# A change to a kernel

A Trainium2 kernel in raw Bass. Each change is traced through the code before it is run; then its result is given, and at the end why.

## The inputs

From the reference program:

~~~python
kernel_name = 'mk_perceiver_d1_seqx_r2_53ed5f'
~~~

The reference program's inputs, by name, type and shape:

~~~text
x: float32 [8, 64, 512]
ctx_1024: float32 [8, 1601, 512]
L0_xattn_Wq: float32 [512, 512]
L0_xattn_bq: float32 [512]
L0_xattn_Wk: float32 [512, 512]
L0_xattn_bk: float32 [512]
L0_xattn_Wv: float32 [512, 512]
L0_xattn_bv: float32 [512]
L0_xattn_Wo: float32 [512, 512]
L0_xattn_bo: float32 [512]
L0_attn_Wl: float32 [512, 512]
L0_attn_Wr: float32 [512, 512]
L0_attn_att_l: float32 [1, 64]
L0_attn_att_r: float32 [1, 64]
L0_attn_Wf: float32 [512, 512]
L0_attn_ln_gamma: float32 [512]
L0_attn_ln_beta: float32 [512]
L0_ffn_router_w: float32 [8, 512]
L0_ffn_router_b: float32 [8]
L0_ffn_w1: float32 [8, 4096, 512]
L0_ffn_b1: float32 [8, 4096]
L0_ffn_w2: float32 [8, 512, 2048]
L0_ffn_b2: float32 [8, 512]
~~~

## The kernel

This version passes the check below. Parts that the changes do not touch are left out, as marked.

~~~python
import concourse.bass as bass
from concourse import mybir
from contextlib import ExitStack
F32 = mybir.dt.float32
I32 = mybir.dt.int32
U32 = mybir.dt.uint32
ALU = mybir.AluOpType
ACT = mybir.ActivationFunctionType
AX = mybir.AxisListType
P = 128
B, S, D = 8, 64, 512
KEYS = 1601
TOK = B * S
T = TOK // P
KD = D // P
JF = KEYS // P
REST = KEYS - JF * P
J = JF + 1
H, HD = 8, 64
E, FF = 8, 2048
M2 = FF // P
W = 64
CH_MAX = 2 * TOK // W + E
PAIRS = B // 2
NC = (KEYS + 511) // 512
NCOLS = [min(512, KEYS - n * 512) for n in range(NC)]
PIECES = 4
SCALE = 1.0 / float(D / 16) ** 0.5
EPS = 1e-5
LOWEST = -3.0e38
class Order:
    def __init__(self, eng, sem, base=0):
        self.eng, self.sem, self.base, self.n = eng, sem, base, 0
    def step(self, ins):
        self.n += 1
        ins.then_inc(self.sem, 1)
        return self.n
    def settle(self, n=None):
        self.eng.wait_ge(self.sem, self.base + (self.n if n is None else n))
    def link(self, ins):
        self.step(ins)
        self.settle()
def perceiver_layer(nc, x, ctx_in, ctxT_in_, wq, bq, wk, bk, wv, bv, wo, bo, wl, wr, att_l, att_r, wf, gamma, beta,
                    rw, rb, w1, b1, w2, b2, out):
    es = ExitStack()
    def sem(name):
        return es.enter_context(nc.semaphore(name))
# ... lines 48 to 54 stand in the diff
        base_i = es.enter_context(nc.sbuf_tensor("base_i", [P, E + 1], I32))
        dest_i = es.enter_context(nc.sbuf_tensor("dest_i", [P, 2, T], I32))
        rows_in = nc.dram_tensor("rows_in", [(CH_MAX + 2) * W, D], F32, kind="Internal").ap()
        rows_out = nc.dram_tensor("rows_out", [(CH_MAX + 2) * W, D], F32, kind="Internal").ap()
        def area(start, *shape):
# ... lines 60 to 66 stand in the diff
            names = "abcd"[:len(shape)]
            return v.rearrange(f"p ({' '.join(names)}) -> p {' '.join(names)}",
                               **dict(zip(names[1:], shape[1:])))
        W1A, W2A, W1B = 0, NW1, NW1 + NW2
        w1buf = [area(W1A, PIECES, 2, KD, 512), area(W1B, PIECES, 2, KD, 512)]
        w2buf = area(W2A, M2, D)
        NT = 2 * KD * KEYS
# ... lines 74 to 141 stand in the diff
        cnt, chs, basef = take(E), take(E), take(E + 1)
        cmp7, cmp9 = take(E, 7), take(E + 1, E)
        endC = at
        at = shared
        b1_s = [take(PIECES, 512) for _ in range(2)]
        cols = take(D)
        b2_s = [cols[0:W, :], take(D)[0:W, :]]
        yrow = cols[W:P, :]
        xg = take(D)[0:W, :]
        xgT = take(KD, W)
        glu = [xn[:, 2, :], take(512)]
# ... lines 153 to 189 stand in the diff
        zero_ok, filled = sem("zero_ok"), sem("filled")
        scattered = sem("scattered")
        w1_in = [[sem(f"w1_in{i}_{n}") for n in range(PIECES)] for i in range(2)]
        w2_in = [sem(f"w2_in{n}") for n in range(2)]
        bias_in = [sem(f"bias_in{i}") for i in range(2)]
# ... lines 195 to 200 left out
        passed = {e.engine: sem(f"passed_{n}") for n, e in (("pe", nc.tensor), ("pool", nc.gpsimd), ("dve", nc.vector))}
        block = es.enter_context(nc.Block())
        def hold(eng, sem_, value):
            eng.wait_ge(sem_, value)
            eng.sem_inc(passed[eng.engine], 1)
        def chunk_range(eng, e):
            lo = eng.value_load(base_i[0:1, bass.ds(e, 1)], min_val=0, max_val=CH_MAX - 1)
            hi = eng.value_load(base_i[0:1, bass.ds(e + 1, 1)], min_val=1, max_val=CH_MAX)
            return lo, hi
# ... lines 210 to 216 stand in the diff
                o_ = n * 2 * KD * 512
                w_ = 2 * KD * NCOLS[n]
                sp.dma_start(ctxT[n].rearrange("p a k c -> p (a k c)"),
                             ctxT_in_[bass.ds(i, 1), :, o_:o_ + w_].rearrange("o p c -> (o p) c")).then_inc(ctxT_in[n], 16)
            def load_rows(i):
                for a_ in range(2):
                    rows = ctx_in[bass.ds(i * 2 + a_, 1), :, :].rearrange("o k d -> (o k) d")
                    sp.dma_start(ctx[a_][:, 0:JF, :],
                                 rows[0:JF * P, :].rearrange("(p j) d -> p j d", j=JF)).then_inc(ctx_in_s, 16)
# ... lines 226 to 234 stand in the diff
                    sp.wait_ge(sc_done, i * NC + (n + 1 - NC))
                    load_turned(i, n)
                sp.wait_ge(av_done, i)
                load_rows(i)
            def load_biases(e, r):
                for a_ in range(2):
                    sp.dma_start(b1_s[r][a_ * W:(a_ + 1) * W, :, :].rearrange("p q c -> p (q c)"),
                                 b1[bass.ds(e, 1), a_, :].rearrange("o c -> (o c)").partition_broadcast(W)).then_inc(bias_in[r], 16)
                sp.dma_start(b2_s[r], b2[bass.ds(e, 1), :].rearrange("o c -> (o c)").partition_broadcast(W)).then_inc(bias_in[r], 16)
# ... lines 244 to 248 left out
            def load_down(e):
                for n in range(2):
                    sp.dma_start(w2buf[:, n * (M2 // 2):(n + 1) * (M2 // 2), :].rearrange("p m d -> p (m d)"),
                                 w2[bass.ds(e, 1), :, n * (NW2 // 2):(n + 1) * (NW2 // 2)].rearrange("o p c -> (o p) c"))\
                      .then_inc(w2_in[n], 16)
            sp.wait_ge(av_done, PAIRS)
# ... lines 255 to 266 stand in the diff
                    _, hi = chunk_range(sp, ep * 2 + r)
                    sp.wait_ge(down_done, hi)
                    load_down(ep * 2 + (r + 1))
                    sp.wait_ge(yrow_ok, hi)
                    load_biases(ep * 2 + (r + 2), r)
                    load_weights(ep * 2 + (r + 2), r)
            _, hi = chunk_range(sp, E - 2)
            sp.wait_ge(down_done, hi)
# ... lines 275 to 280 left out
        def _(pool):
# ... lines 282 to 301 left out
            o.link(g.affine_select(out=place, in_=place, compare_op=ALU.not_equal, fill=1.0, base=-S,
                                   pattern=[[-1, S]], channel_multiplier=1))
            for i in range(2):
# ... lines 305 to 344 stand in the diff
            for k in range(2):
                for t in range(T):
                    pool.indirect_dma_start(
                        out=rows_in, out_offset=bass.IndirectOffsetOnAxis(ap=dest_i[:, k, t:t + 1].bitcast(U32), axis=0),
                        in_=xn[:, t, :], in_offset=None).then_inc(scattered, 16)
            pool.wait_ge(gate_ok, 1)
            pool.wait_ge(scattered, 16 * 2 * T)
# ... lines 352 to 363 left out
            for t in range(T):
                for k in range(2):
                    pool.indirect_dma_start(
                        out=got[:, k, t, :], out_offset=None, in_=rows_out,
                        in_offset=bass.IndirectOffsetOnAxis(ap=dest_i[:, k, t:t + 1].bitcast(U32), axis=0)).then_inc(got_in[t], 16)
        @block.scalar
        def _(act):
            a = nc.scalar
            for dst, src in ((bq_s, bq), (bk_s, bk), (bv_s, bv)):
                act.dma_start(dst, src).then_inc(small_in, 16)
            act.dma_start(rw_s, rw).then_inc(small_in, 16)
            act.dma_start(bo_s, bo.partition_broadcast(P)).then_inc(wide_in, 16)
# ... lines 376 to 381 stand in the diff
                             ACT.Copy).then_inc(xnT_ok, 1)
            act.wait_ge(small_in, 16 * 7)
            for m in range(KD):
                act.wait_ge(q_done, m + 1)
                a.activation(qT[:, m, :], bank[(0, 1, 6, 7)[m]][:, :], ACT.Identity,
                             bias=bq_s[:, m:m + 1]).then_inc(qT_ok, 1)
            for m in range(KD):
                act.wait_ge(qk_done, m + 1)
# ... lines 390 to 433 stand in the diff
                for u in range(2):
                    act.wait_ge(lin_ok, c * 2 + (u + 1))
                    a.activation(glu[u], glu[u], ACT.Silu).then_inc(silu_ok, 1)
                    act.wait_ge(hidt_done, c * 2 + (u + 1))
                    a.activation(hidT[:, u, :, :], bank[5 + u][:, :].rearrange("p (c n) -> p c n", c=4),
                                 ACT.Copy).then_inc(hidT_ok, 1)
        @block.tensor
        def _(pe):
            mm = nc.tensor.matmul
            def tr(dst, src, n=P):
                return nc.tensor.transpose(dst, src, ident[0:n, 0:n])
            def blocks(dst, lhs, rhs):
                for k in range(KD):
                    ins = mm(dst, lhs(k), rhs(k), start=(k == 0), stop=(k == KD - 1))
                return ins
            pe.wait_ge(const_ok, 1)
            for t in range(T):
                pe.wait_ge(xn_ok, t + 1)
                for k in range(KD):
                    ins = tr(bank[2 + t][:, k * P:(k + 1) * P], xn[:, t, k * P:(k + 1) * P])
# ... lines 454 to 462 left out
                    .then_inc(qk_done, 1)
            for t in range(T):
                ins = blocks(bank[0][:, t:t + 1], lambda k: qT[:, k, t * P:(t + 1) * P], lambda k: bk_s[:, k:k + 1])
# ... lines 466 to 558 stand in the diff
                mm(bank[5][:, t * E:(t + 1) * E], below, both[:, t, :], start=True, stop=(t == 0))
                for u in range(t):
                    mm(bank[5][:, t * E:(t + 1) * E], ones, both[:, u, :], start=False, stop=(u == t - 1))
            for t in range(T):
                ins = mm(bank[5][:, T * E:(T + 1) * E], ones, both[:, t, :], start=(t == 0), stop=(t == T - 1))
            ins.then_inc(rank_done, 1)
            def turn_rows(n):
                hold(pe, xg_in, n)
                for k in range(KD):
                    ins = tr(bank[7][:, k * W:(k + 1) * W], xg[:, k * P:(k + 1) * P], W)
                ins.then_inc(xgt_done, 1)
            def up(r, q):
                for k in range(KD):
                    for a_ in range(2):
                        ins = mm(bank[q][a_ * W:(a_ + 1) * W, :], xgT[:, k, :], w1buf[r][:, q, a_, k, :],
# ... lines 574 to 607 left out
                            down(1, n)
        @block.vector
# ... lines 610 to 711 stand in the diff
            o.link(v.tensor_tensor(lg, bank[4][:, 0:T * E].rearrange("p (t e) -> p t e", t=T), wideT(rb_s), ALU.add))
            def pick(src, best, hot):
# ... lines 714 to 775 left out
def kernel(**inputs):
# ... lines 777 to 785 left out
    b1 = a["L0_ffn_b1"].reshape(E, 2, 2, 2, 512)
# ... lines 787 to 810 left out
    ins, args = {}, []
    for name, arr in arrays.items():
        arr = np.ascontiguousarray(arr)
        ins[f"in_{name}"] = arr
        args.append(nc.dram_tensor(f"in_{name}", arr.shape, mybir.dt.from_np(arr.dtype), kind="ExternalInput").ap())
    args.append(nc.dram_tensor("out", (TOK, D), F32, kind="ExternalOutput").ap())
# ... lines 817 to 819 left out
~~~

## The check

Each version is built for the chip and then run in the instruction-level simulator with its race detector on. The run must end, and the outputs must be finite and agree with the reference within bounds. A version can fail by a data race, a semaphore race, a deadlock, NaN or inf, wrong values, a read of memory that it has not written, or a refusal by the build. The simulator fills memory that was never written with NaN and refuses most reads of bytes that still belong to an earlier tile.

## Change 1, to the kernel above

~~~diff
--- before.py
+++ after.py
@@ -48,7 +48,7 @@
     with es:
         NW1 = M2 * 2 * KD * P
         NW2 = M2 * D
-        NARENA = 53100
+        NARENA = 53184
         arena = es.enter_context(nc.sbuf_tensor("arena", [P, NARENA], F32))
         psum = es.enter_context(nc.psum_tensor("psum", [P, 8 * 512], F32))
         bank = [psum[:, i * 512:(i + 1) * 512] for i in range(8)]
@@ -60,7 +60,7 @@
             n = 1
             for s in shape:
                 n *= s
-            assert start + n <= NARENA
+            assert start + n <= NARENA, start + n
             v = arena[:, start:start + n]
             if len(shape) == 1:
                 return v
@@ -74,68 +74,54 @@
         NCTX = J * D
         ctxT = [area(n * 2 * KD * 512, 2, KD, NCOLS[n]) for n in range(NC)]
         ctx = [area(NT + i * NCTX, J, D) for i in range(2)]
-        at = NT
-        wq_s = area(at, KD, D)
-        wk_s = area(at + KD * D, KD, D)
-        xnT = area(at + 2 * KD * D, KD, TOK)
-        qT = area(at + 3 * KD * D, KD, TOK)
-        NB = KD * D
-        att_tmp = area(W1B, 4, 512)
-        assert NT + 2 * NCTX <= W1B + 2048
-        at = W1B + 2048
-        wv_s, wo_s, wl_s, wr_s, wf_s = (area(at + i * NB, KD, D) for i in range(5))
-        aT = area(at + 5 * NB, KD, TOK)
-        qkT = area(at + 6 * NB, KD, TOK)
-        vT = qkT
-        hT = aT
-        fr = wv_s.rearrange("p k d -> p (k d)").rearrange("p (t d) -> p t d", t=T)
-        hsT = vT
-        xT = hT
-        assert 7 * NB + 2048 <= NW1
-        at = W1B + NW1
+        at = NT + 2 * NCTX
         def take(*shape):
             nonlocal at
-            v = area(at, *shape)
             n = 1
-            for s in shape:
-                n *= s
+            for d_ in shape:
+                n *= d_
             at += n
-            return v
+            return area(at - n, *shape)
+        wv_s, wo_s, wl_s, wr_s, wf_s = (take(KD, D) for _ in range(5))
+        wq_s, wk_s, xnT, qT = wl_s, wr_s, wf_s, wo_s
+        qkT = take(KD, TOK)
+        x2T = qkT
+        pr = take(KEYS)
+        bo_s = pr[:, 0:D]
+        ao = take(D)
+        place = take(S)
+        same = take(P)
+        zeros = take(P)
+        assert at <= W1B + NW1, at
+        at = W1B + NW1
         xres = take(T, D)
         xn = take(T, D)
-        h_nat = xn
         ident = take(P)
-        ones = take(P)
-        same = take(P)
-        below = take(P)
-        place = take(S)
-        bq_s, bk_s, bv_s = take(KD), take(KD), take(KD)
-        iota = take(E)
-        over = take(7)
-        tri = take(E + 1, E)
-        rb_s = take(E)
-        rw_s = take(KD, E)
-        attl_s, attr_s = take(HD), take(HD)
-        stats, mv, rstd = take(T, 6), take(T, 2), take(T)
-        half = take(1)
         gate = take(2, T)
         shared = at
-        pr = take(KEYS)
-        prT = take(J, P)
+        gamma_s, beta_s = take(D), take(D)
         qp = take(KD, P)
-        ao = take(D)
+        v_nat, vT, h_nat, hT, fr, att_p = take(D), take(KD, P), take(D), take(KD, P), take(D), take(D)
+        wide = [take(D) for _ in range(2)]
+        yn, hsT = v_nat, vT
+        aT = hT
+        ones = take(P)
+        below = take(P)
+        bq_s, bk_s, bv_s = take(KD), take(KD), take(KD)
+        iota, over, tri = take(E), take(7), take(E + 1, E)
+        rb_s, rw_s = take(E), take(KD, E)
+        attl_s, attr_s = take(HD), take(HD)
+        stats, mv, rstd, half = take(T, 6), take(T, 2), take(T), take(1)
         bkq = take(T)
         bkq1, mx, mxr, nb, den, rec = (take(1) for _ in range(6))
-        bo_s = take(D)
-        zeros = take(D)
+        sl, sr, slm, srx = take(H), take(H), take(H), take(2)
+        lg = take(T, E)
+        over_prT = at
+        prT = take(J, P)
         endB = at
-        at = shared
-        lk = [take(D) for _ in range(2)]
-        spread = [take(2, H, S) for _ in range(1)][0]
-        gamma_s, beta_s = take(D), take(D)
-        sl, sr, slm, srx = take(T, H), take(T, H), take(T, H), take(2)
-        mxl = take(P)
-        lg, eq, cand, oh1, oh2, lg2, both, rank = (take(T, E) for _ in range(8))
+        at = over_prT
+        mxl = wide[0][:, 0:P]
+        eq, cand, oh1, oh2, lg2, both, rank = (take(T, E) for _ in range(7))
         top = take(2, T)
         idx, ew, wsum = take(T), take(T), take(T)
         dst_f = take(2, T)
@@ -153,37 +139,36 @@
         hid = [xn[:, 3, :], take(512)]
         hidT = xn[:, 0:2, :].rearrange("p u (c n) -> p u c n", c=4)
         endD = at
-        print("SBUF floats", endB, endC, endD)
         assert max(endB, endC, endD) <= NARENA, (endB, endC, endD)
         got = area(W1A, 2, T, D)
-        x_in = sem("x_in")
+        x_in = [sem(f"x_in{t}") for t in range(T)]
         wqk_in = sem("wqk_in")
         small_in = sem("small_in")
-        wide_in = sem("wide_in")
+        wide_in, gb_in = sem("bo_in"), sem("gamma_beta_in")
         ctxT_in = [sem(f"ctxT_in{n}") for n in range(NC)]
         ctx_in_s = sem("ctx_in")
         wc_in = sem("wc_in")
         const_ok = sem("const_ok")
         p_order, v_order, a_order = sem("p_order"), sem("v_order"), sem("a_order")
-        rstd_ok = sem("rstd_ok")
-        var_ok = sem("var_ok")
-        xn_ok = sem("xn_ok")
-        xb_ok = sem("xb_ok")
+        var_ok = [sem(f"var{n}_ok") for n in range(4)]
+        rstd_ok = [sem(f"rstd{n}_ok") for n in range(4)]
+        xn_ok, xb_ok = sem("xn_ok"), sem("xb_ok")
         xt_done, xnT_ok = sem("xt_done"), sem("xnT_ok")
         q_done, qT_ok = sem("q_done"), sem("qT_ok")
         qk_done, qkT_ok = sem("qk_done"), sem("qkT_ok")
         bkq_done, bkq_ok = sem("bkq_done"), sem("bkq_ok")
         qp_ok, sc_done, row_order, nb_ok, exp_ok = sem("qp_ok"), sem("sc_done"), sem("row_order"), sem("nb_ok"), sem("exp_ok")
-        prt_done, prt_act, prt_dve = sem("prt_done"), sem("prt_act"), sem("prt_dve")
+        prt_done, prT_ok = sem("prt_done"), sem("prT_ok")
         av_done, rec_ok, ao_ok, at_done, aT_ok = sem("av_done"), sem("rec_ok"), sem("ao_ok"), sem("at_done"), sem("aT_ok")
-        v_done, vT_ok = sem("v_done"), sem("vT_ok")
+        v_done, v_ok, vt_done, vT_ok = sem("v_done"), sem("v_ok"), sem("vt_done"), sem("vT_ok")
         o_done, x1_ok = sem("o_done"), sem("x1_ok")
         h_ok, ht_done, hT_ok = sem("h_ok"), sem("ht_done"), sem("hT_ok")
-        f_done, fr_ok = sem("f_done"), sem("fr_ok")
-        srs_ok, srT_done, mxl_ok, srm_done = sem("srs_ok"), sem("srT_done"), sem("mxl_ok"), sem("srm_done")
+        fl_done, fr_done, fr_ok = sem("fl_done"), sem("fr_done"), sem("fr_ok")
+        side_order, sr_ok, srT_done, mxl_ok, srm_done = sem("side_order"), sem("sr_ok"), sem("srT_done"), sem("mxl_ok"), sem("srm_done")
         spread_ok, st_done, arg_ok, pexp_ok = sem("spread_ok"), sem("st_done"), sem("arg_ok"), sem("pexp_ok")
         pden_done, pn_ok, hs_done, hsT_ok = sem("pden_done"), sem("pn_ok"), sem("hs_done"), sem("hsT_ok")
-        wf_done, yn_ok, x2_ok = sem("wf_done"), sem("yn_ok"), sem("x2_ok")
+        wf_done, yn_ok, g_order, x2_ok = sem("wf_done"), sem("yn_ok"), sem("g_order"), sem("x2_ok")
+        n_order = sem("n_order")
         xn2_ok, x2t_done, xT_ok = sem("xn2_ok"), sem("x2t_done"), sem("xT_ok")
         lg_done, top_ok, ew_ok, hot_ok, rank_done = sem("lg_done"), sem("top_ok"), sem("ew_ok"), sem("hot_ok"), sem("rank_done")
         base_ok, dest_ok, gate_ok = sem("base_ok"), sem("dest_ok"), sem("gate_ok")
@@ -210,7 +195,7 @@
         @block.sync
         def _(sp):
             for t in range(T):
-                sp.dma_start(xres[:, t, :], x[t * P:(t + 1) * P, :]).then_inc(x_in, 16)
+                sp.dma_start(xres[:, t, :], x[t * P:(t + 1) * P, :]).then_inc(x_in[t], 16)
             sp.dma_start(wq_s, wq).then_inc(wqk_in, 16)
             sp.dma_start(wk_s, wk).then_inc(wqk_in, 16)
             def load_turned(i, n):
@@ -226,9 +211,10 @@
                     sp.dma_start(ctx[a_][0:REST, JF, :], rows[JF * P:KEYS, :]).then_inc(ctx_in_s, 16)
             for n in range(NC):
                 load_turned(0, n)
+            load_rows(0)
+            sp.dma_start(wv_s, wv).then_inc(wc_in, 16)
             sp.wait_ge(bkq_done, 1)
-            load_rows(0)
-            for src, dst in ((wv, wv_s), (wo, wo_s), (wl, wl_s), (wr, wr_s), (wf, wf_s)):
+            for src, dst in ((wo, wo_s), (wl, wl_s), (wr, wr_s), (wf, wf_s)):
                 sp.dma_start(dst, src).then_inc(wc_in, 16)
             with sp.Fori(1, PAIRS) as i:
                 for n in range(NC):
@@ -255,12 +241,7 @@
             load_weights(0, 0)
             load_down(0)
             sp.wait_ge(lg_done, T)
-            sp.wait_ge(pn_ok, T)
             load_weights(1, 1)
-            sp.wait_ge(gate_ok, 1)
-            sp.wait_ge(scattered, 16 * 2 * T)
-            load_biases(0, 0)
-            load_biases(1, 1)
             sp.wait_ge(base_ok, 1)
             with sp.Fori(0, E // 2 - 1) as ep:
                 for r in range(2):
@@ -305,40 +286,47 @@
                 o.link(g.memset(same[i * S:(i + 1) * S, i * S:(i + 1) * S], 1.0))
             for e in range(1, E + 1):
                 o.link(g.memset(tri[:, e, 0:e], 1.0))
-            o.settle()
             g.memset(zeros, 0.0).then_inc(const_ok, 1)
-            pool.wait_ge(const_ok, 1)
-            for n in range((CH_MAX + 2) * W // P):
-                pool.dma_start(rows_in[n * P:(n + 1) * P, :], zeros).then_inc(filled, 16)
-                pool.dma_start(rows_out[n * P:(n + 1) * P, :], zeros).then_inc(filled, 16)
-            def layer_rstd(n):
-                pool.wait_ge(var_ok, n + 1)
-                g.tensor_tensor(rstd[:, n % T:n % T + 1], mv[:, n % T, 1:2], half, ALU.pow).then_inc(rstd_ok, 1)
+            def layer_rstd(kind, n, col):
+                pool.wait_ge(var_ok[kind], n + 1)
+                g.tensor_tensor(rstd[:, col:col + 1], mv[:, col, 1:2], half, ALU.pow).then_inc(rstd_ok[kind], 1)
             for n in range(T):
-                layer_rstd(n)
+                layer_rstd(0, n, n)
             pool.wait_ge(wide_in, 16)
             for t in range(T):
                 pool.wait_ge(xn_ok, t + 1)
                 g.tensor_tensor(xres[:, t, :], xres[:, t, :], bo_s, ALU.add).then_inc(xb_ok, 1)
             def queries(i):
                 g.tensor_copy(qp, qkT[:, :, bass.ds(i * P, P)]).then_inc(qp_ok, 1)
+            def tile_rows(ap, t):
+                return ap[:, bass.ds(t, 1), :].rearrange("p o d -> p (o d)")
+            def tile_c(t, more):
+                layer_rstd(1, t, 1)
+                if more:
+                    pool.wait_ge(sc_done, t * NC + 2 * NC)
+                    queries(t + 2)
+                layer_rstd(2, t, 2)
+                og = Order(pool, g_order, t * 2)
+                pool.wait_ge(yn_ok, t + 1)
+                og.link(g.tensor_tensor(yn, yn, gamma_s, ALU.mult))
+                og.link(g.tensor_tensor(yn, yn, beta_s, ALU.add))
+                rows = tile_rows(xres, t)
+                g.tensor_tensor(rows, rows, yn, ALU.add).then_inc(x2_ok, 1)
+                layer_rstd(3, t, 3)
             pool.wait_ge(qkT_ok, KD)
             queries(0)
-            with pool.Fori(1, PAIRS) as i:
-                pool.wait_ge(sc_done, i * NC)
-                queries(i)
-            for n in range(T, 3 * T):
-                layer_rstd(n)
-            for t in range(T):
-                pool.wait_ge(yn_ok, t + 1)
-                if t == 0:
-                    pool.wait_ge(wide_in, 48)
-                buf = xn[:, t, :]
-                o.link(g.tensor_tensor(buf, buf, gamma_s, ALU.mult))
-                o.link(g.tensor_tensor(buf, buf, beta_s, ALU.add))
-                g.tensor_tensor(xres[:, t, :], xres[:, t, :], buf, ALU.add).then_inc(x2_ok, 1)
-            for n in range(3 * T, 4 * T):
-                layer_rstd(n)
+            pool.wait_ge(sc_done, NC)
+            queries(1)
+            pool.wait_ge(gb_in, 32)
+            with pool.Fori(0, PAIRS - 2) as t:
+                tile_c(t, True)
+            tile_c(PAIRS - 2, False)
+            pool.wait_ge(const_ok, 1)
+            wide_zeros = zeros.unsqueeze(1).to_broadcast([P, KD, P])
+            for n in range((CH_MAX + 2) * W // P):
+                for table in (rows_in, rows_out):
+                    pool.dma_start(table[n * P:(n + 1) * P, :].rearrange("p (k c) -> p k c", k=KD), wide_zeros).then_inc(filled, 16)
+            tile_c(PAIRS - 1, False)
             pool.wait_ge(filled, 32 * ((CH_MAX + 2) * W // P))
             pool.wait_ge(dest_ok, 1)
             pool.wait_ge(xn2_ok, T)
@@ -376,6 +364,8 @@
             act.dma_start(rb_s, rb.partition_broadcast(P)).then_inc(small_in, 16)
             act.dma_start(attl_s, att_l.partition_broadcast(P)).then_inc(small_in, 16)
             act.dma_start(attr_s, att_r.partition_broadcast(P)).then_inc(small_in, 16)
+            act.dma_start(gamma_s, gamma.partition_broadcast(P)).then_inc(gb_in, 16)
+            act.dma_start(beta_s, beta.partition_broadcast(P)).then_inc(gb_in, 16)
             for t in range(T):
                 act.wait_ge(xt_done, t + 1)
                 a.activation(xnT[:, :, t * P:(t + 1) * P], bank[2 + t][:, :].rearrange("p (k c) -> p k c", k=KD),
@@ -390,44 +380,62 @@
                 a.activation(qkT[:, m, :], bank[2 + m][:, :], ACT.Copy).then_inc(qkT_ok, 1)
             act.wait_ge(bkq_done, 1)
             a.activation(bkq, bank[0][:, 0:T], ACT.Copy).then_inc(bkq_ok, 1)
-            with act.Fori(0, PAIRS) as i:
+            def wide_exp(i):
                 act.wait_ge(nb_ok, i + 1)
                 a.activation(pr, psum[:, 0:KEYS], ACT.Exp, bias=nb, scale=SCALE, accum_out=den).then_inc(exp_ok, 1)
-                for n in (0, 2):
+            def turned_exps(i):
+                for n in range(NC):
                     act.wait_ge(prt_done, i * NC + (n + 1))
-                    a.activation(prT[:, 4 * n:4 * n + 4, :], bank[4][:, :].rearrange("p (j c) -> p j c", j=4),
-                                 ACT.Copy).then_inc(prt_act, 1)
-                act.wait_ge(at_done, i + 1)
-                a.activation(aT[:, :, bass.ds(i * P, P)], bank[7][:, :].rearrange("p (k c) -> p k c", k=KD),
-                             ACT.Copy).then_inc(aT_ok, 1)
-            act.wait_ge(aT_ok, PAIRS)
-            act.dma_start(gamma_s, gamma.partition_broadcast(P)).then_inc(wide_in, 16)
-            act.dma_start(beta_s, beta.partition_broadcast(P)).then_inc(wide_in, 16)
-            for m in range(KD):
-                act.wait_ge(v_done, m + 1)
-                a.activation(vT[:, m, :], bank[m][:, :], ACT.Identity, bias=bv_s[:, m:m + 1]).then_inc(vT_ok, 1)
-            for t in range(T):
-                act.wait_ge(ht_done, t + 1)
-                a.activation(hT[:, :, t * P:(t + 1) * P], bank[t][:, :].rearrange("p (k c) -> p k c", k=KD),
-                             ACT.Copy).then_inc(hT_ok, 1)
-            for t in range(T):
-                act.wait_ge(f_done, 2 * t + 2)
-                a.activation(fr[:, t, :], bank[t][:, :], ACT.Copy).then_inc(fr_ok, 1)
-            for t in range(T):
+                    if n < NC - 1:
+                        ins = a.activation(prT[:, 4 * n:4 * n + 4, :], bank[n].rearrange("p (j c) -> p j c", j=4), ACT.Copy)
+                    else:
+                        ins = a.activation(prT[0:REST, JF, :], bank[n][0:REST, 0:P], ACT.Copy)
+                    ins.then_inc(prT_ok, 1)
+            def turned(dst, src, done, n, ok):
+                act.wait_ge(done, n)
+                a.activation(dst, src.rearrange("p (k c) -> p k c", k=KD), ACT.Copy).then_inc(ok, 1)
+            def values(t):
+                act.wait_ge(v_done, t + 1)
+                a.activation(v_nat, bank[5], ACT.Copy).then_inc(v_ok, 1)
+                act.wait_ge(vt_done, t + 1)
+                for k in range(KD):
+                    ins = a.activation(vT[:, k, :], bank[6][:, k * P:(k + 1) * P], ACT.Identity, bias=bv_s[:, k:k + 1])
+                ins.then_inc(vT_ok, 1)
+                turned(hT, bank[5], ht_done, t + 1, hT_ok)
+            def right_side(t):
+                act.wait_ge(fr_done, t + 1)
+                a.activation(fr, bank[7], ACT.Copy).then_inc(fr_ok, 1)
+            def heads(t):
                 act.wait_ge(arg_ok, t + 1)
-                a.activation(att_tmp[:, t, :], att_tmp[:, t, :], ACT.Exp).then_inc(pexp_ok, 1)
-            for t in range(T):
-                for b2_ in range(2):
-                    act.wait_ge(hs_done, 2 * t + b2_ + 1)
-                    a.activation(hsT[:, :, t * P + b2_ * S:t * P + (b2_ + 1) * S],
-                                 bank[4 + 2 * (t % 2) + b2_][:, 0:KD * S].rearrange("p (k c) -> p k c", k=KD),
-                                 ACT.Copy).then_inc(hsT_ok, 1)
-            for t in range(T):
-                act.wait_ge(x2t_done, t + 1)
-                a.activation(xT[:, :, t * P:(t + 1) * P], bank[t][:, :].rearrange("p (k c) -> p k c", k=KD),
-                             ACT.Copy).then_inc(xT_ok, 1)
+                a.activation(att_p, att_p, ACT.Exp).then_inc(pexp_ok, 1)
+                act.wait_ge(hs_done, t + 1)
+                for b_ in range(2):
+                    ins = a.activation(hsT[:, :, b_ * S:(b_ + 1) * S], bank[6 + b_][:, 0:KD * S].rearrange("p (k c) -> p k c", k=KD), ACT.Copy)
+                ins.then_inc(hsT_ok, 1)
+            wide_exp(0)
+            turned_exps(0)
+            turned(aT, bank[7], at_done, 1, aT_ok)
+            with act.Fori(1, PAIRS) as i:
+                values(i - 1)
+                wide_exp(i)
+                right_side(i - 1)
+                turned_exps(i)
+                heads(i - 1)
+                turned(aT, bank[7], at_done, i + 1, aT_ok)
+            values(PAIRS - 1)
+            right_side(PAIRS - 1)
+            heads(PAIRS - 1)
+            for t in range(T):
+                turned(x2T[:, :, t * P:(t + 1) * P], bank[(0, 1, 2, 3)[t]], x2t_done, t + 1, xT_ok)
             act.wait_ge(top_ok, 1)
             a.activation(ew, ew, ACT.Exp).then_inc(ew_ok, 1)
+            act.wait_ge(gate_ok, 1)
+            act.wait_ge(scattered, 16 * 2 * T)
+            for e in range(2):
+                for a_ in range(2):
+                    act.dma_start(b1_s[e][a_ * W:(a_ + 1) * W, :, :].rearrange("p q c -> p (q c)"),
+                                  b1[e, a_, :].partition_broadcast(W)).then_inc(bias_in[e], 16)
+                act.dma_start(b2_s[e], b2[e, :].partition_broadcast(W)).then_inc(bias_in[e], 16)
             act.wait_ge(base_ok, 1)
             total = act.value_load(base_i[0:1, E:E + 1], min_val=1, max_val=CH_MAX)
             with act.Fori(0, total) as c:
@@ -466,93 +474,109 @@
             ins.then_inc(bkq_done, 1)
             pe.wait_ge(qkT_ok, KD)
             pe.wait_ge(bkq_ok, 1)
-            with pe.Fori(0, PAIRS) as i:
-                hold(pe, qp_ok, i + 1)
-                for n in range(NC):
-                    hold(pe, ctxT_in[n], i * 16 + 16)
-                    for k in range(KD):
-                        for a_ in range(2):
-                            ins = mm(psum[a_ * S:(a_ + 1) * S, n * 512:n * 512 + NCOLS[n]], qp[:, k, a_ * S:(a_ + 1) * S],
-                                     ctxT[n][:, a_, k, :], start=(k == 0), stop=(k == KD - 1))
-                    ins.then_inc(sc_done, 1)
+            def scores(i, n):
+                hold(pe, ctxT_in[n], i * 16 + 16)
+                for k in range(KD):
+                    for a_ in range(2):
+                        ins = mm(psum[a_ * S:(a_ + 1) * S, n * 512:n * 512 + NCOLS[n]], qp[:, k, a_ * S:(a_ + 1) * S],
+                                 ctxT[n][:, a_, k, :], start=(k == 0), stop=(k == KD - 1))
+                ins.then_inc(sc_done, 1)
+            def turn_exps(i):
                 hold(pe, exp_ok, i + 1)
                 for n in range(NC):
-                    if n >= 2:
-                        hold(pe, (prt_act, prt_dve)[n % 2], i * 2 + 1)
                     for j in range(4 * n, min(4 * n + 4, J)):
                         w_ = REST if j == JF else P
-                        ins = tr(bank[4 + n % 2][0:w_, (j % 4) * P:(j % 4 + 1) * P], pr[:, j * P:j * P + w_])
+                        ins = tr(bank[n][0:w_, (j % 4) * P:(j % 4 + 1) * P], pr[:, j * P:j * P + w_])
                     ins.then_inc(prt_done, 1)
-                hold(pe, ctx_in_s, i * 64 + 64)
-                for j in range(J):
+            def weigh(i, js):
+                for j in js:
+                    if j == 0:
+                        hold(pe, ctx_in_s, i * 64 + 64)
                     if j % 4 == 0:
-                        n = j // 4
-                        hold(pe, (prt_act, prt_dve)[n % 2], i * 2 + (n // 2 + 1))
+                        hold(pe, prT_ok, i * NC + (j // 4 + 1))
                     w_ = REST if j == JF else P
                     for a_ in range(2):
-                        ins = mm(bank[6][a_ * S:(a_ + 1) * S, :], prT[0:w_, j, a_ * S:(a_ + 1) * S], ctx[a_][0:w_, j, :],
+                        ins = mm(bank[4][a_ * S:(a_ + 1) * S, :], prT[0:w_, j, a_ * S:(a_ + 1) * S], ctx[a_][0:w_, j, :],
                                  start=(j == 0), stop=(j == J - 1))
-                ins.then_inc(av_done, 1)
-                hold(pe, ao_ok, i + 1)
+                    if j == J - 1:
+                        ins.then_inc(av_done, 1)
+            def turn(dst, src, ok, n, done):
+                hold(pe, ok, n)
                 for k in range(KD):
-                    ins = tr(bank[7][:, k * P:(k + 1) * P], ao[:, k * P:(k + 1) * P])
-                ins.then_inc(at_done, 1)
-            pe.wait_ge(aT_ok, PAIRS)
+                    ins = tr(dst[:, k * P:(k + 1) * P], src[:, k * P:(k + 1) * P])
+                ins.then_inc(done, 1)
+            def project(dst, lhsT, w_, ok, n, done):
+                hold(pe, ok, n)
+                blocks(dst, lambda k: lhsT[:, k, :], lambda k: w_[:, k, :]).then_inc(done, 1)
+            def step_bc(i, b, c):
+                t = i - 1
+                if b:
+                    hold(pe, qp_ok, i + 1)
+                    scores(i, 0)
+                if c:
+                    project(bank[5], aT, wv_s, aT_ok, t + 1, v_done)
+                if b:
+                    scores(i, 1)
+                if c:
+                    turn(bank[6], v_nat, v_ok, t + 1, vt_done)
+                if b:
+                    scores(i, 2)
+                if c:
+                    project(bank[7], vT, wo_s, vT_ok, t + 1, o_done)
+                if b:
+                    scores(i, 3)
+                if c:
+                    turn(bank[5], h_nat, h_ok, t + 1, ht_done)
+                    project(bank[6], hT, wl_s, hT_ok, t + 1, fl_done)
+                    blocks(bank[7], lambda k: hT[:, k, :], lambda k: wr_s[:, k, :]).then_inc(fr_done, 1)
+                if b:
+                    turn_exps(i)
+                if c:
+                    hold(pe, sr_ok, t + 1)
+                    tr(bank[5][0:H, 0:P], sr).then_inc(srT_done, 1)
+                if b:
+                    weigh(i, range(0, 2))
+                if c:
+                    hold(pe, mxl_ok, t + 1)
+                    mm(bank[5][:, 256:256 + H], mxl[0:H, :], ident[0:H, 0:H], start=True, stop=True).then_inc(srm_done, 1)
+                if b:
+                    weigh(i, range(2, 5))
+                if c:
+                    hold(pe, spread_ok, t + 1)
+                    for n in range(2):
+                        ins = mm(bank[6 + n], same, wide[n], start=True, stop=True)
+                    ins.then_inc(st_done, 1)
+                if b:
+                    weigh(i, range(5, 8))
+                if c:
+                    hold(pe, pexp_ok, t + 1)
+                    mm(bank[5], same, att_p, start=True, stop=True).then_inc(pden_done, 1)
+                if b:
+                    weigh(i, range(8, 10))
+                if c:
+                    hold(pe, pn_ok, t + 1)
+                    for h in range(H):
+                        for b_ in range(2):
+                            q = (h % 2) * HD
+                            ins = mm(bank[6 + b_][q:q + HD, (h // 2) * S:(h // 2 + 1) * S],
+                                     fr[b_ * S:(b_ + 1) * S, h * HD:(h + 1) * HD],
+                                     att_p[b_ * S:(b_ + 1) * S, h * S:(h + 1) * S], start=True, stop=True)
+                    ins.then_inc(hs_done, 1)
+                if b:
+                    weigh(i, range(10, J))
+                if c:
+                    project(bank[5], hsT, wf_s, hsT_ok, t + 1, wf_done)
+                if b:
+                    turn(bank[7], ao, ao_ok, i + 1, at_done)
+            step_bc(0, True, False)
             pe.wait_ge(wc_in, 16 * 5)
-            for m in range(KD):
-                blocks(bank[m][:, :], lambda k: wv_s[:, k, m * P:(m + 1) * P], lambda k: aT[:, k, :]).then_inc(v_done, 1)
-            pe.wait_ge(vT_ok, KD)
-            for t in range(T):
-                blocks(bank[4 + t][:, :], lambda k: vT[:, k, t * P:(t + 1) * P], lambda k: wo_s[:, k, :]).then_inc(o_done, 1)
-            for t in range(T):
-                pe.wait_ge(h_ok, t + 1)
-                for k in range(KD):
-                    ins = tr(bank[t][:, k * P:(k + 1) * P], h_nat[:, t, k * P:(k + 1) * P])
-                ins.then_inc(ht_done, 1)
-            for t in range(T):
-                pe.wait_ge(hT_ok, t + 1)
-                blocks(bank[4 + t][:, :], lambda k: hT[:, k, t * P:(t + 1) * P], lambda k: wl_s[:, k, :]).then_inc(f_done, 1)
-                blocks(bank[t][:, :], lambda k: hT[:, k, t * P:(t + 1) * P], lambda k: wr_s[:, k, :]).then_inc(f_done, 1)
-            for t in range(T):
-                pe.wait_ge(srs_ok, t + 1)
-                tr(bank[4 + t][0:H, 0:P], sr[:, t, :]).then_inc(srT_done, 1)
-                pe.wait_ge(mxl_ok, t + 1)
-                mm(bank[4 + t][:, 256:256 + H], mxl[0:H, :], ident[0:H, 0:H], start=True, stop=True).then_inc(srm_done, 1)
-            def self_scores(t):
-                pe.wait_ge(spread_ok, t + 1)
-                if t == 0:
-                    pe.wait_ge(fr_ok, T)
-                mm(bank[0][:, :], same, spread[:, 0, :, :].rearrange("p h n -> p (h n)"), start=True, stop=True)
-                mm(bank[1][:, :], same, spread[:, 1, :, :].rearrange("p h n -> p (h n)"), start=True, stop=True).then_inc(st_done, 1)
-            def self_weigh(t):
-                pe.wait_ge(pexp_ok, t + 1)
-                mm(bank[2 + t % 2][:, :], same, att_tmp[:, t, :], start=True, stop=True).then_inc(pden_done, 1)
-                pe.wait_ge(pn_ok, t + 1)
-                if t >= 2:
-                    pe.wait_ge(hsT_ok, 2 * (t - 1))
-                for b_ in range(2):
-                    for h in range(H):
-                        q = (h % 2) * HD
-                        ins = mm(bank[4 + 2 * (t % 2) + b_][q:q + HD, (h // 2) * S:(h // 2 + 1) * S],
-                                 fr[b_ * S:(b_ + 1) * S, t, h * HD:(h + 1) * HD],
-                                 att_tmp[b_ * S:(b_ + 1) * S, t, h * S:(h + 1) * S], start=True, stop=True)
-                    ins.then_inc(hs_done, 1)
-            self_scores(0)
-            for t in range(T):
-                if t + 1 < T:
-                    self_scores(t + 1)
-                self_weigh(t)
-            for t in range(T):
-                pe.wait_ge(hsT_ok, 2 * t + 2)
-                blocks(bank[t][:, :], lambda k: hsT[:, k, t * P:(t + 1) * P], lambda k: wf_s[:, k, :]).then_inc(wf_done, 1)
-            for t in range(T):
-                pe.wait_ge(xn2_ok, t + 1)
-                for k in range(KD):
-                    ins = tr(bank[t][:, k * P:(k + 1) * P], xn[:, t, k * P:(k + 1) * P])
-                ins.then_inc(x2t_done, 1)
-            for t in range(T):
+            with pe.Fori(1, PAIRS) as i:
+                step_bc(i, True, True)
+            step_bc(PAIRS, False, True)
+            for t in range(T):
+                turn(bank[t], xn[:, t, :], xn2_ok, t + 1, x2t_done)
                 pe.wait_ge(xT_ok, t + 1)
-                blocks(bank[4][:, t * E:(t + 1) * E], lambda k: xT[:, k, t * P:(t + 1) * P], lambda k: rw_s[:, k, :])\
+                blocks(bank[4][:, t * E:(t + 1) * E], lambda k: x2T[:, k, t * P:(t + 1) * P], lambda k: rw_s[:, k, :])\
                     .then_inc(lg_done, 1)
             pe.wait_ge(hot_ok, 1)
             for t in range(T):
@@ -610,102 +634,121 @@
         def _(dve):
             v = nc.vector
             o = Order(dve, v_order)
-            def norm_stats(n, src):
-                t = n % T
-                o.link(v.bn_stats(stats[:, t, :], src))
-                o.link(v.bn_aggr(mv[:, t, :], stats[:, t, :]))
-                v.tensor_scalar(mv[:, t, 1:2], mv[:, t, 1:2], EPS, None, ALU.add).then_inc(var_ok, 1)
-            def normalise(n, dst, src):
-                t = n % T
-                dve.wait_ge(rstd_ok, n + 1)
-                return v.tensor_scalar(dst, src, mv[:, t, 0:1], rstd[:, t:t + 1], ALU.subtract, ALU.mult)
-            for t in range(T):
-                if t == 0:
-                    dve.wait_ge(x_in, 16 * T)
-                norm_stats(t, xres[:, t, :])
-            for t in range(T):
-                normalise(t, xn[:, t, :], xres[:, t, :]).then_inc(xn_ok, 1)
-            dve.wait_ge(bkq_ok, 1)
-            with dve.Fori(0, PAIRS) as i:
+            def norm_stats(kind, col, src, oc):
+                dve.sem_inc(passed[dve.engine], 1)
+                oc.link(v.bn_stats(stats[:, col, :], src))
+                dve.sem_inc(passed[dve.engine], 1)
+                oc.link(v.bn_aggr(mv[:, col, :], stats[:, col, :]))
+                v.tensor_scalar(mv[:, col, 1:2], mv[:, col, 1:2], EPS, None, ALU.add).then_inc(var_ok[kind], 1)
+            def normalise(kind, n, col, dst, src):
+                dve.wait_ge(rstd_ok[kind], n + 1)
+                return v.tensor_scalar(dst, src, mv[:, col, 0:1], rstd[:, col:col + 1], ALU.subtract, ALU.mult)
+            for t in range(T):
+                dve.wait_ge(x_in[t], 16)
+                norm_stats(0, t, xres[:, t, :], o)
+                if t:
+                    normalise(0, t - 1, t - 1, xn[:, t - 1, :], xres[:, t - 1, :]).then_inc(xn_ok, 1)
+            normalise(0, T - 1, T - 1, xn[:, T - 1, :], xres[:, T - 1, :]).then_inc(xn_ok, 1)
+            def tile_rows(ap, t):
+                return ap[:, bass.ds(t, 1), :].rearrange("p o d -> p (o d)")
+            def row_max(i):
                 ob = Order(dve, row_order, i * 3)
                 ob.link(v.tensor_copy(bkq1, bkq[:, bass.ds(i, 1)]))
-                dve.wait_ge(sc_done, i * NC + NC)
+                hold(dve, sc_done, i * NC + NC)
                 ob.link(v.tensor_reduce(mx, psum[:, 0:KEYS], AX.X, ALU.max))
                 ob.link(v.tensor_tensor(mxr, mx, bkq1, ALU.add))
                 v.tensor_scalar(nb, bkq1, mxr, SCALE, ALU.subtract, ALU.mult).then_inc(nb_ok, 1)
+            def row_recip(i):
                 dve.wait_ge(exp_ok, i + 1)
                 v.reciprocal(rec, den).then_inc(rec_ok, 1)
-                for n in (1, 3):
-                    dve.wait_ge(prt_done, i * NC + (n + 1))
-                    if n == 1:
-                        v.tensor_copy(prT[:, 4:8, :], bank[5][:, :].rearrange("p (j c) -> p j c", j=4)).then_inc(prt_dve, 1)
-                    else:
-                        v.tensor_copy(prT[0:REST, JF, :], bank[5][0:REST, 0:P]).then_inc(prt_dve, 1)
-                dve.wait_ge(av_done, i + 1)
-                dve.wait_ge(rec_ok, i + 1)
-                v.tensor_scalar(ao, bank[6][:, :], rec, None, ALU.mult).then_inc(ao_ok, 1)
-            for t in range(T):
-                dve.wait_ge(o_done, t + 1)
-                dve.wait_ge(xb_ok, t + 1)
-                o.link(v.tensor_tensor(xres[:, t, :], bank[4 + t][:, :], xres[:, t, :], ALU.add))
-                norm_stats(T + t, xres[:, t, :])
-                normalise(T + t, xn[:, t, :], xres[:, t, :]).then_inc(h_ok, 1)
-            for t in range(T):
-                for side, (att, dst) in enumerate(((attl_s, sl), (attr_s, sr))):
-                    tmp = lk[side]
-                    if side:
-                        dve.wait_ge(fr_ok, t + 1)
-                        o.link(v.scalar_tensor_tensor(out=tmp, in0=fr[:, t, :], scalar=0.01, in1=fr[:, t, :],
-                                                      op0=ALU.mult, op1=ALU.max))
-                    else:
-                        dve.wait_ge(f_done, 2 * t + 1)
-                        o.link(v.tensor_scalar(tmp, bank[4 + t][:, :], 0.01, None, ALU.mult))
-                        o.link(v.tensor_tensor(tmp, bank[4 + t][:, :], tmp, ALU.max))
-                    th = tmp.rearrange("p (h d) -> p h d", h=H)
-                    o.link(v.tensor_tensor(th, th, att.unsqueeze(1).to_broadcast([P, H, HD]), ALU.mult))
-                    ins = v.tensor_reduce(dst[:, t, :], th, AX.X, ALU.add)
-                    if side:
-                        ins.then_inc(srs_ok, 1)
-                    else:
-                        o.step(ins)
-            o.settle()
-            for t in range(T):
+            def attended(i):
+                hold(dve, av_done, i + 1)
+                hold(dve, rec_ok, i + 1)
+                v.tensor_scalar(ao, bank[4], rec, None, ALU.mult).then_inc(ao_ok, 1)
+            def add_cross(t):
+                on = Order(dve, n_order, t * 9)
+                hold(dve, o_done, t + 1)
+                rows = tile_rows(xres, t)
+                on.link(v.tensor_tensor(rows, bank[7], rows, ALU.add))
+                norm_stats(1, 1, rows, on)
+                normalise(1, t, 1, h_nat, rows).then_inc(h_ok, 1)
+            def side(t, n):
+                os_ = Order(dve, side_order, t * 10 + 4 * n)
+                tmp = wide[n]
+                if n:
+                    dve.wait_ge(fr_ok, t + 1)
+                    os_.link(v.scalar_tensor_tensor(out=tmp, in0=fr, scalar=0.01, in1=fr, op0=ALU.mult, op1=ALU.max))
+                else:
+                    dve.wait_ge(fl_done, t + 1)
+                    os_.link(v.tensor_scalar(tmp, bank[6], 0.01, None, ALU.mult))
+                    os_.link(v.tensor_tensor(tmp, bank[6], tmp, ALU.max))
+                th = tmp.rearrange("p (h d) -> p h d", h=H)
+                att = (attl_s, attr_s)[n]
+                os_.link(v.tensor_tensor(th, th, att.unsqueeze(1).to_broadcast([P, H, HD]), ALU.mult))
+                ins = v.tensor_reduce((sl, sr)[n], th, AX.X, ALU.add)
+                if n:
+                    ins.then_inc(sr_ok, 1)
+                else:
+                    os_.link(ins)
+            def spread_left(t):
+                os_ = Order(dve, side_order, t * 10 + 6)
                 dve.wait_ge(srT_done, t + 1)
-                o.link(v.tensor_reduce(srx[0:H, :], bank[4 + t][0:H, 0:P].rearrange("h (b m) -> h b m", b=2), AX.X, ALU.max))
+                os_.link(v.tensor_reduce(srx[0:H, :], bank[5][0:H, 0:P].rearrange("h (b m) -> h b m", b=2), AX.X, ALU.max))
                 v.tensor_copy(mxl[0:H, :].rearrange("h (b m) -> h b m", b=2),
                               srx[0:H, :].unsqueeze(2).to_broadcast([H, 2, S])).then_inc(mxl_ok, 1)
                 dve.wait_ge(srm_done, t + 1)
-                o.link(v.tensor_tensor(slm[:, t, :], sl[:, t, :], bank[4 + t][:, 256:256 + H], ALU.add))
-            def spread_left(t):
-                if t:
-                    dve.wait_ge(st_done, t)
-                wide = place.unsqueeze(1).to_broadcast([P, H, S])
-                o.link(v.tensor_tensor(spread[:, 0, :, :], sl[:, t, :].unsqueeze(2).to_broadcast([P, H, S]), wide, ALU.mult))
-                v.tensor_tensor(spread[:, 1, :, :], slm[:, t, :].unsqueeze(2).to_broadcast([P, H, S]), wide, ALU.mult)\
+                os_.link(v.tensor_tensor(slm, sl, bank[5][:, 256:256 + H], ALU.add))
+                mask = place.unsqueeze(1).to_broadcast([P, H, S])
+                os_.link(v.tensor_tensor(wide[0].rearrange("p (h n) -> p h n", h=H), sl.unsqueeze(2).to_broadcast([P, H, S]), mask, ALU.mult))
+                v.tensor_tensor(wide[1].rearrange("p (h n) -> p h n", h=H), slm.unsqueeze(2).to_broadcast([P, H, S]), mask, ALU.mult)\
                     .then_inc(spread_ok, 1)
-            spread_left(0)
-            for t in range(T):
+            def exponents(t):
+                os_ = Order(dve, side_order, t * 10 + 9)
                 dve.wait_ge(st_done, t + 1)
-                dst = att_tmp[:, t, :]
-                o.link(v.tensor_tensor(dst.rearrange("p (h n) -> p h n", h=H),
-                                       bank[0][:, :].rearrange("p (h n) -> p h n", h=H),
-                                       sr[:, t, :].unsqueeze(2).to_broadcast([P, H, S]), ALU.add))
-                v.tensor_tensor(dst, dst, bank[1][:, :], ALU.subtract).then_inc(arg_ok, 1)
-                if t + 1 < T:
-                    dve.wait_ge(arg_ok, t + 1)
-                    spread_left(t + 1)
+                os_.link(v.tensor_tensor(att_p.rearrange("p (h n) -> p h n", h=H), bank[6].rearrange("p (h n) -> p h n", h=H),
+                                         sr.unsqueeze(2).to_broadcast([P, H, S]), ALU.add))
+                v.tensor_tensor(att_p, att_p, bank[7], ALU.subtract).then_inc(arg_ok, 1)
+            def shares(t):
+                on = Order(dve, n_order, t * 9 + 3)
                 dve.wait_ge(pden_done, t + 1)
-                o.link(v.reciprocal(lk[t % 2], bank[2 + t % 2][:, :]))
-                v.tensor_tensor(dst, dst, lk[t % 2], ALU.mult).then_inc(pn_ok, 1)
-            for t in range(T):
+                on.link(v.reciprocal(wide[0], bank[5]))
+                v.tensor_tensor(att_p, att_p, wide[0], ALU.mult).then_inc(pn_ok, 1)
+            def add_self(t):
+                on = Order(dve, n_order, t * 9 + 4)
                 dve.wait_ge(wf_done, t + 1)
-                o.link(v.tensor_tensor(xn[:, t, :], bank[t][:, :], xn[:, t, :], ALU.add))
-                norm_stats(2 * T + t, xn[:, t, :])
-                normalise(2 * T + t, xn[:, t, :], xn[:, t, :]).then_inc(yn_ok, 1)
-            for t in range(T):
-                dve.wait_ge(x2_ok, t + 1)
-                norm_stats(3 * T + t, xres[:, t, :])
-                normalise(3 * T + t, xn[:, t, :], xres[:, t, :]).then_inc(xn2_ok, 1)
+                on.link(v.tensor_tensor(yn, bank[5], h_nat, ALU.add))
+                norm_stats(2, 2, yn, on)
+                normalise(2, t, 2, yn, yn).then_inc(yn_ok, 1)
+                hold(dve, x2_ok, t + 1)
+                rows = tile_rows(xres, t)
+                norm_stats(3, 3, rows, on)
+                normalise(3, t, 3, tile_rows(xn, t), rows).then_inc(xn2_ok, 1)
+            dve.wait_ge(bkq_ok, 1)
+            dve.wait_ge(small_in, 16 * 7)
+            row_max(0)
+            row_recip(0)
+            attended(0)
+            dve.wait_ge(xb_ok, T)
+            with dve.Fori(1, PAIRS) as i:
+                t = i - 1
+                add_cross(t)
+                row_max(i)
+                side(t, 0)
+                row_recip(i)
+                side(t, 1)
+                spread_left(t)
+                exponents(t)
+                shares(t)
+                attended(i)
+                add_self(t)
+            t = PAIRS - 1
+            add_cross(t)
+            side(t, 0)
+            side(t, 1)
+            spread_left(t)
+            exponents(t)
+            shares(t)
+            add_self(t)
             dve.wait_ge(lg_done, T)
             wideE = lambda ap: ap.unsqueeze(2).to_broadcast([P, T, E])
             wideT = lambda ap: ap.unsqueeze(1).to_broadcast([P, T, E])
~~~

### Trace

1. The diff, in order.
   - NARENA 53100 → 53184, and `area`'s assert gains a message.
   - The arena layout is redone. Aliases: `wq_s, wk_s, xnT, qT` over `wl_s, wr_s, wf_s, wo_s`; `x2T = qkT`; `bo_s` inside `pr`; `yn, hsT = v_nat, vT`; `aT = hT`. `same`, `place` and `zeros` sit below W1B+NW1, and `zeros` is [P, 128].
   - Semaphores: `x_in`, `var_ok` and `rstd_ok` become lists; `prT_ok`, `v_ok`, `vt_done`, `side_order`, `n_order` and `g_order` are new.
   - SP: `load_rows(0)` and `wv` come before `bkq_done`; the waits on `pn_ok`, `gate_ok` and `scattered` and the first bias loads go.
   - Pool: fills move late, and `tile_c` does the per-tile work. ACT: gamma/beta loads, a pipelined loop, bias loads.
   - PE: `step_bc` interleaves scores (banks 0-3), weighing (bank 4) and self-attention (banks 5-7).
   - DVE: per-tile helpers in one loop over i, with t = i-1.

2. Space. NW1 = 16384, NW2 = 8192, W1B = 24576, NT = 12808, NCTX = 6656.
   - The lower part starts at 26120. Adding 5·2048, 2048, 1601, 512, 64, 128 and 128 gives 40841, within 40960.
   - The upper part: 40960 + 4096 + 128 + 8 = 45192 (`shared`). It reaches 51452 at `over_prT`, and 1664 more gives 53116 ≤ 53184.
   - endD is 45192 + 4096 + 1024 + 512 + 256 + 512 + 512 = 52104.
   - Arena bytes: 212736. `base_i` (36) and `dest_i` (32) make 212804, against about 208 KiB. Little remains before allocator rounding; the printed tensors likely fit.

3. Are the overlaid weights loaded too early? `wo`, `wl`, `wr` and `wf` land on qT, wq, wk and xnT. SP keeps `wait_ge(bkq_done, 1)` ahead of them. The bkq matmul is the last reader of qT and follows the q and qk matmuls. The Trainium skill's TensorE page says matmuls complete in program order, so this closes. `load_rows(0)` writes 12808..26120, which no early operand shares.

4. Can `pr` overwrite `bo_s` under Pool? `wide_exp(0)` needs nb_ok 1, which needs scores(0), then qp_ok 1. Pool's `queries(0)` comes after the four `bo_s` adds on its queue and after the `qkT_ok` wait. Each Q7 core takes its share in queue order, and the copy's completion joins all eight cores, so the adds precede the exponential.

5. Order counts per tile.
   - `n_order`: add_cross 1+2 = 3, shares 1 → 4, add_self 1+2+2 → 9. Bases 0, 3, 4 and stride 9 match.
   - `side_order`: 4, then 2, then 3, then 1 = 10. Bases 0, 4, 6, 9 match.
   - `g_order`: 2 per tile, and `row_order`: 3. No wait is off by one.

6. Does the pipeline lock? At i=1, t=0, PE runs scores(1,0), v, scores(1,1), turn v, scores(1,2), o, scores(1,3). DVE's add_cross(0) needs only o_done 1 and a Pool rstd. Pool's `tile_c(0)` supplies that before waiting for sc_done 8. ACT does values(0), wide_exp(1), right_side(0), turned_exps(1), heads(0). DVE reaches shares(0) before attended(1), and PE needs pn_ok 1 before its last weigh. Pool supplies queries 2 and 3 in tile_c(0) and tile_c(1). No cycle appears.

7. PSUM reuse inside one tile.
   - Bank 6: v transposed, released by vT_ok; fl is read by DVE before sr_ok; st is read before arg_ok; hs is released by hsT_ok.
   - Bank 7: o is read before h_ok; fr is released by fr_ok through sr_ok; st and hs likewise.
   - Bank 5: v (v_ok), h transposed (hT_ok), sr/srm (spread_ok), pden (pn_ok), then wf.
   What releases bank 5 after wf, for the next tile's v?

8. The reader is add_self(0): `on.link(v.tensor_tensor(yn, bank[5], h_nat, ALU.add))`, after wf_done 1. The next writer is PE at i=2: `project(bank[5], aT, wv_s, aT_ok, t + 1, v_done)`, t=1. PE's waits in between are ao_ok 2, qp_ok 3, ctxT_in[0] ≥ 48 and aT_ok 2.
   - ao_ok 2 comes from `attended(1)`, which DVE issues before `add_self(0)`.
   - aT_ok 2 follows at_done 2, hence only ao_ok 2.
   - qp_ok 3 comes from `queries(t + 2)` in tile_c(0), before `layer_rstd(2, t, 2)` and before yn_ok.
   - ctxT_in follows sc_done.
   None follows DVE's read of bank 5, so it is unordered against the PE write.

9. The same gap reaches SBUF, with a longer window. `yn` is `v_nat`. For tile 0, DVE writes yn, takes statistics, waits for Pool's rstd, normalises it and signals yn_ok 1. Pool then multiplies by gamma, adds beta and reads it into xres. Only x2_ok 1 ends its life.
   - The next writer is ACT, values(1): `act.wait_ge(v_done, t + 1)` with value 2, then `a.activation(v_nat, bank[5], ACT.Copy)`.
   - v_done 2 is PE's project from step 8, so it follows ao_ok 2, aT_ok 2 and qp_ok 3, none of which follows x2_ok 1. ACT's own earlier waits (hs_done 1, at_done 2) precede yn's first write or are independent of it.
   - Does DVE's later `hold(dve, x2_ok, t + 1)` protect it? It delays add_cross(1), but v_done 2 does not need add_cross(1).

10. The last trip is tighter. `step_bc(PAIRS, False, True)` has no scores: PE waits for aT_ok 4 and projects tile 3 into bank 5. ACT then overwrites `v_nat`, while tile 2's yn may still await Pool's rstd or its three elementwise ops. On the PE/ACT side stand four transposes, a copy and four matmuls. On the other stand a PSUM add, bn_stats, bn_aggr, the EPS add, a pow, a normalise and three Pool ops. Overlap is plausible in simulated time as well as unordered.

11. `zeros`, at 40713..40841, lies inside `w1buf[1]` (24576..40960). Pool issues the 26 fill DMAs before tile_c(3) but waits for `filled` only after it. SP's `load_weights(1, 1)` waits for av_done 4 and lg_done 4. `lg_done` 4 follows tile_c(3), which shows the fills were issued, not completed. The body of `load_weights` is left out; the printed waits before it do not order the fills' reads of `zeros`. This is a second candidate, met later.

12. Early bias loads: ACT waits for gate_ok 1 and `scattered` at 128 before writing b1_s/b2_s over the old scratch. `scattered` follows `filled`, and gate_ok follows routing. This closes on the printed lines.

13. Weighing: sizes and counts hold and no wait cycle appears. Tile t's `yn` and bank 5 can be overwritten by tile t+1's value projection without any semaphore from their readers, first at i=2. That is met before the `zeros` overlap. The forecast is a data race on bank 5 or on `v_nat`/`yn`; wrong values would be only a consequence.

Verdict before the run: it fails with a data race (chance of passing: 8 in 100).

### Result

The version failed with a data race.

~~~text
PsumBankConflict: PSUM bank conflict (core 0): PE WRITE(psum) and the earlier DVE READ(psum) both use PSUM bank 5, partitions 0-31, and nothing orders them: the earlier instruction is DVE instruction #50 and engine PE is only synchronized with DVE instructions through #49.
Prior Instruction I-1782 : DVE TensorTensor wait:S[wf_done]>=R[DVE_DVE___fori_1652_i_snap_1655] out=[dt.float32@arena_set+46728:[[53184, 128], [1, 512]]] in=[dt.float32@psum_set+2560:[[4096, 128], [1, 512]], dt.float32@arena_set+47752:[[53184, 128], [1, 512]]] op=AluOpType.add  update:S[n_order]++1
Current Instruction I-1004 :  PE Matmult out=[dt.float32@psum_set+2560:[[4096, 128], [1, 512]]] in=[dt.float32@arena_set+26120:[[53184, 128], [1, 512]], dt.float32@arena_set+48264:[[53184, 128], [1, 128]]] start_tensor_calc=True stop_tensor_calc=False tile_size=(128, 128) tile_position=(0, 0) 
~~~

## Trying a fix

Steps 8 and 9: DVE #50, I-1782 (psum+2560, `wf_done`), meets PE's value projection I-1004; PE knows DVE through #49. Waiting for the previous tile's `x2_ok` frees bank 5 and `yn` together. Step 11's `zeros`, likely overwritten by `load_weights(1, 1)`, needs `filled`.

~~~diff
--- before.py
+++ after.py
@@ -242,4 +242,5 @@
             load_down(0)
             sp.wait_ge(lg_done, T)
+            sp.wait_ge(filled, 32 * ((CH_MAX + 2) * W // P))
             load_weights(1, 1)
             sp.wait_ge(base_ok, 1)
@@ -515,4 +516,5 @@
                     scores(i, 0)
                 if c:
+                    hold(pe, x2_ok, t)
                     project(bank[5], aT, wv_s, aT_ok, t + 1, v_done)
                 if b:
~~~

`x2_ok` t follows tile t-1's bank 5 read and Pool's last use of `yn`; ACT inherits it through `v_done`. That tile needs nothing from PE past `wf_done` and `av_done`, both already issued, so no cycle forms; at t=0 the wait is for zero. The 26 fills give 416, the awaited count. The remaining risk is a fault hidden in the later experts' phase, whose overlays changed and whose lines are partly left out. Chance of passing: 77 in 100.

The patched version passed the check.

The run confirms that both waits together pass; neither hunk was tried alone, and the patched version was not run on a chip. It cures the bank 5 fault and orders `yn` too. It gives up the overlap of a tile's value projection, and of the PE work queued behind it such as `scores(i, 1)`, with the previous tile's `yn` arithmetic. Bank 5 alone needs only an order after DVE's read. The `filled` hunk rests partly on a guess at the left-out body of `load_weights`.

## Why change 1 failed

The deciding rule, from the message and the Trainium skill's PSUM page, is that two engines on one bank and quadrant need an order.

The old kernel projected values once, after `pe.wait_ge(aT_ok, PAIRS)`. It gave each tile's wf its own `bank[t]`, rewritten only after `pe.wait_ge(xn2_ok, t + 1)`.

A chip lacks the order too. If the accesses overlap, that page gives `PSUM_COLLISION` and wrong read data. Whether they overlap there was not run.

The trace in hindsight. Step 8 decided it. The recounts agree: 26120, 40841, 45192, 51452, 53116, 52104, nine `n_order` and ten `side_order` counts, 26 fills. The failing result settles the bank 5 doubt only.

Steps 9 and 10, `yn` on `v_nat`, were not run alone. An order taken just after DVE's read of bank 5 would not cover them, since Pool still has to use `yn`. In the patched version PE holds `x2_ok` before the projection, and ACT's copy into `v_nat` follows through `v_done`.

Step 11 rests partly on the left-out body of `load_weights`. In the patched version SP waits for all fills before `load_weights(1, 1)`, so their reads of `zeros` are over by then.

To carry over. When separate phases are merged into one pipelined loop over shared banks and scratch, take the last reader of each in trip t and, where the first writer in trip t+1 is on another engine, find the wait or chain of waits by which it follows that reader. An increment carried by an instruction ahead of that reader on the reader's engine does not count.
